# A change to a kernel

A Trainium2 kernel in Tile. Each change is traced through the code before it is run; then its result is given, and at the end why.

## The inputs

From the reference program:

~~~python
kernel_name = 'mk_xattn_ffn_d2_seqx_r4_4ac187'
~~~

The reference program's inputs, by name, type and shape:

~~~text
x: float32 [4, 1024, 256]
ctx_1024: float32 [4, 64, 256]
L0_xattn_conv_w: float32 [4, 256, 256]
L0_xattn_conv_b: float32 [256]
L0_ffn_routing_W: float32 [8, 256]
L0_ffn_expert_bias: float32 [8]
L0_ffn_sW1: float32 [256, 128]
L0_ffn_sb1: float32 [128]
L0_ffn_sW2: float32 [128, 256]
L0_ffn_sb2: float32 [256]
L0_ffn_rW1: float32 [8, 256, 128]
L0_ffn_rb1: float32 [8, 128]
L0_ffn_rW2: float32 [8, 128, 256]
L0_ffn_rb2: float32 [8, 256]
L1_xattn_Wq: float32 [256, 1024]
L1_xattn_bq: float32 [1024]
L1_xattn_Wk: float32 [256, 1024]
L1_xattn_bk: float32 [1024]
L1_xattn_Wv: float32 [256, 1024]
L1_xattn_bv: float32 [1024]
L1_xattn_Wo: float32 [1024, 256]
L1_xattn_bo: float32 [256]
L1_ffn_Wr: float32 [256, 8]
L1_ffn_W1: float32 [8, 256, 384]
L1_ffn_W2: float32 [8, 384, 256]
L1_ffn_W3: float32 [8, 256, 384]
~~~

## The kernel

This version passes the check below. Parts that the changes do not touch are left out, as marked.

~~~python
import math
from contextlib import ExitStack
import concourse.bass as bass
import concourse.tile as tile
from concourse import mybir
from concourse._compat import with_exitstack
from concourse.masks import make_identity
F32 = mybir.dt.float32
I32 = mybir.dt.int32
AF = mybir.ActivationFunctionType
ALU = mybir.AluOpType
AX = mybir.AxisListType
P = 128
B, T, D = 4, 1024, 256
NC = D // P
S = 64
GT = 4
GN = GT * P
E = 8
CONV = 512
RATE = 4
COMP = S // RATE
HEADS, HD = 16, 64
HP = HEADS // 2
HK = HEADS * S
HID = 384
NH = HID // P
EPS = 1e-5
OFF_M, OFF_VO = 0, NC * HK
OFF_W3, OFF_W2, EXPERT = NC * HID, 2 * NC * HID, 2 * NC * HID + NH * D
SLOT = max(OFF_VO + HP * D, 2 * EXPERT)
WHY = "worked out from counts, which cannot leave these bounds"
N = B * T
CAP = N + P
TILES = (2 * N + E * (P - 1)) // P
SPARE = TILES - 2 * N // P
ROWS = E * CAP + SPARE * P
EXTRA = (0, 4)
def interleave(main, side):
    for _ in main:
        next(side, None)
    for _ in side:
        pass
@with_exitstack
def kernel_body(
    ctx: ExitStack,
    tc: tile.TileContext,
    x: bass.AP,
# ... lines 49 to 73 left out
):
    nc = tc.nc
    const = ctx.enter_context(tc.tile_pool(name="const", bufs=1))
    xpool = ctx.enter_context(tc.tile_pool(name="xres", bufs=1))
    bigpool = ctx.enter_context(tc.tile_pool(name="big", bufs=1))
    small = ctx.enter_context(tc.tile_pool(name="small", bufs=2))
    ps_mm = ctx.enter_context(tc.tile_pool(name="ps_mm", bufs=6, space=bass.MemoryType.PSUM))
    ps_o = ctx.enter_context(tc.tile_pool(name="ps_o", bufs=2, space=bass.MemoryType.PSUM))
    route = ctx.enter_context(tc.tile_pool(name="route", bufs=1))
    w0_stack = ctx.enter_context(ExitStack())
    wpool = w0_stack.enter_context(tc.tile_pool(name="w0", bufs=1))
    a_stack = w0_stack.enter_context(ExitStack())
    work0 = a_stack.enter_context(tc.tile_pool(name="work0", bufs=2))
    big = bigpool.tile([P, B * SLOT], F32, tag="big", name="big")
    def att(b, lo, n, parts=slice(None)):
        at = b * SLOT + lo
        return big[parts, at : at + n]
    def spare(b, lo, n):
        return att(b, OFF_VO + lo, n)
    class Scratch:
        def __init__(self, b):
            self.b, self.at = b, 0
        def tile(self, shape, dtype, tag, name):
            dims = dict(zip("abc", shape[1:]))
            ap = spare(self.b, self.at, math.prod(dims.values()))[: shape[0]]
            self.at += math.prod(dims.values())
            return ap.rearrange(f"p ({' '.join(dims)}) -> p {' '.join(dims)}", **dims)
    def mm_tile(name):
        return ps_mm.tile([P, GN], F32, tag="mm", name=name)
    def o_tile(name):
        return ps_o.tile([P, D], F32, tag="o", name=name)
    xres = [[xpool.tile([P, GT, D], F32, tag=f"x{b}{h}", name=f"x_{b}_{h}") for h in range(2)] for b in range(B)]
    rows = x.rearrange("b (h j p) d -> b h p j d", h=2, p=P)
    xs_tiles = {}
    def load_group(b, h):
        xs = work0.tile([P, GT, D], F32, tag="xs", name=f"xs_{b}_{h}", bufs=3)
        lo, end = (COMP, CONV) if h == 0 else (CONV + S, T)
        full = (GT - 1) * P
        nc.sync.dma_start(xs[:, : GT - 1, :], x[b, lo : lo + full, :].rearrange("(j p) d -> p j d", p=P))
        nc.sync.dma_start(xs[: end - lo - full, GT - 1, :], x[b, lo + full : end, :])
        if h == 1:
            nc.sync.dma_start(xs[P - S :, GT - 1, :], mem[b])
        nc.sync.dma_start(xres[b][h], rows[b, h])
        xs_tiles[b, h] = xs
    l0_order = [(b, 1) for b in range(B)] + [(b, 0) for b in range(B)]
    for k in range(3):
        load_group(*l0_order[k])
    w1_0 = wpool.tile([P, E, NC, P], F32, tag="w1_0", name="w1_0")
    w2_0 = wpool.tile([P, E, D], F32, tag="w2_0", name="w2_0")
    b2_0 = wpool.tile([P, E, D], F32, tag="b2_0", name="b2_0")
    sw1 = work0.tile([P, NC, P], F32, tag="sw1", name="sw1", bufs=1)
    sw2 = work0.tile([P, D], F32, tag="sw2", name="sw2", bufs=1)
    sb2_r = work0.tile([1, D], F32, tag="sb2_r", name="sb2_r", bufs=1)
    b1_c = work0.tile([P, E + 1], F32, tag="b1_c", name="b1_c", bufs=1)
    sb1_c = b1_c[:, E:]
    rw_0 = work0.tile([P, NC, E], F32, tag="rw_0", name="rw_0", bufs=1)
    eb_0 = work0.tile([P, E], F32, tag="eb_0", name="eb_0", bufs=1)
# ... lines 131 to 136 left out
    ident = const.tile([P, P], F32, tag="ident", name="ident")
    make_identity(nc, ident)
    neg_half = const.tile([P, GT], F32, tag="neg_half", name="neg_half")
    nc.gpsimd.memset(neg_half, -0.5)
    half_c = const.tile([P, 2 * B * GT * 2], F32, tag="half_c", name="half_c")
    nc.gpsimd.memset(half_c, 0.5)
    before = const.tile([P, E, E], F32, tag="before", name="before")
# ... lines 144 to 146 left out
    wr_1 = const.tile([P, NC, E], F32, tag="wr_1", name="wr_1")
    nc.scalar.dma_start(wr_1, Wr.rearrange("(c p) e -> p c e", p=P))
    bo_bc = const.tile([P, D], F32, tag="bo_bc", name="bo_bc")
    nc.scalar.dma_start(bo_bc, bo.partition_broadcast(P))
    zeros_c = const.tile([P, D // 8], F32, tag="zeros", name="zeros")
    nc.gpsimd.memset(zeros_c, 0.0)
    zeros = zeros_c.unsqueeze(1).to_broadcast([P, 8, D // 8])
    ones = const.tile([P, P], F32, tag="ones", name="ones")
    nc.gpsimd.memset(ones, 1.0)
    tri = const.tile([P, P], F32, tag="tri", name="tri")
# ... lines 157 to 160 left out
    cap_c = const.tile([P, GT, E], F32, tag="cap_c", name="cap_c")
    for e in range(E):
        nc.gpsimd.memset(cap_c[:, :, e : e + 1], float(e * CAP))
    tile_i = const.tile([P, TILES], I32, tag="tile_i", name="tile_i")
    nc.gpsimd.iota(tile_i, [[1, TILES]], base=0, channel_multiplier=0)
    tile_n = const.tile([P, TILES], F32, tag="tile_n", name="tile_n")
    nc.gpsimd.tensor_copy(tile_n, tile_i)
    row_i = const.tile([P, 1], I32, tag="row_i", name="row_i")
    nc.gpsimd.iota(row_i, [[0, 1]], base=0, channel_multiplier=1)
    row_n = const.tile([P, 1], F32, tag="row_n", name="row_n")
    nc.gpsimd.tensor_copy(row_n, row_i)
    token_i = const.tile([P, 2 * B, GT], I32, tag="token_i", name="token_i")
    nc.gpsimd.iota(token_i.rearrange("p g j -> p (g j)"), [[P, 2 * B * GT]], base=0, channel_multiplier=1)
    last_rstd = []
    def ln_begin(src, parts, name):
        stats = small.tile([P, GT, 6], F32, tag="stats", name=f"stats_{name}")
        mv = small.tile([P, GT, 2], F32, tag="mv", name=f"mv_{name}", bufs=4)
        ve = small.tile([P, GT], F32, tag="ve", name=f"ve_{name}", bufs=4)
        rstd = small.tile([P, GT], F32, tag="rstd", name=f"rstd_{name}", bufs=4)
        n = len(parts)
        if min(parts) < P:
            nc.vector.memset(mv, 0.0)
        for j, p in enumerate(parts):
            nc.vector.bn_stats(stats[:p, j, :], src[:p, j, :])
            nc.vector.bn_aggr(mv[:p, j, :], stats[:p, j, :])
        nc.vector.tensor_scalar_add(ve[:, :n], mv[:, :n, 1], EPS)
        last_rstd.append(nc.gpsimd.tensor_tensor(rstd[:, :n], ve[:, :n], neg_half[:, :n], ALU.pow))
        return mv, rstd
    def ln_end(dst, src, parts, name, state, on_act=False):
        mv, rstd = state
        n = len(parts)
        if on_act:
            shift = small.tile([P, GT], F32, tag="shift", name=f"shift_{name}", bufs=4)
            nc.vector.scalar_tensor_tensor(shift[:, :n], mv[:, :n, 0], -1.0, rstd[:, :n], ALU.mult, ALU.mult)
            for j, p in enumerate(parts):
                nc.scalar.activation(
                    dst[:p, j, :], src[:p, j, :], AF.Identity, bias=shift[:p, j : j + 1], scale=rstd[:p, j : j + 1]
                )
            return
        for j, p in enumerate(parts):
            nc.vector.tensor_scalar(
                dst[:p, j, :], src[:p, j, :], mv[:p, j, 0:1], rstd[:p, j : j + 1], ALU.subtract, ALU.mult
            )
    def layernorm(dst, src, parts, name):
        ln_end(dst, src, parts, name, ln_begin(src, parts, name))
    def transposed(xn, name, pool, tag="xnT"):
        xnT = pool.tile([P, NC, GN], F32, tag=tag, name=f"xnT_{name}")
        for c in range(NC):
            tr = mm_tile(f"tr_{name}_{c}")
            for j in range(GT):
                nc.tensor.transpose(tr[:, j * P : (j + 1) * P], xn[:, j, c * P : (c + 1) * P], ident)
            nc.scalar.copy(xnT[:, c, :], tr)
        return xnT
    def gate_logits(xnT, w, name):
        ps = mm_tile(f"gl_{name}")
        for j in range(GT):
            for c in range(NC):
                nc.tensor.matmul(
                    ps[:, j * E : (j + 1) * E],
                    xnT[:, c, j * P : (j + 1) * P],
                    w[:, c, :],
                    start=(c == 0),
                    stop=(c == NC - 1),
                )
        return ps[:, : GT * E].rearrange("p (j e) -> p j e", e=E)
    def top2(a, name, each):
        gt = small.tile([P, GT, E, E], F32, tag="gt", name=f"gt_{name}", bufs=1)
        eq = small.tile([P, GT, E, E], F32, tag="eq", name=f"eq_{name}", bufs=1)
        sel = small.tile([P, GT, E], F32, tag="sel", name=f"sel_{name}")
# ... lines 230 to 239 left out
        return sel
    def unordered(inst, group):
        tc.declare_no_dep(inst.ins, group=group, reason="disjoint rows")
        tc.add_to_no_dep_group(group, inst.ins)
    class Layer:
        def __init__(self, n, offsets, pool):
            self.n, self.pool = n, pool
            self.extra = EXTRA[n]
            self.xsorted = tc.dram_tile([ROWS, D + self.extra], F32, name=f"xsorted{n}")
            if self.extra:
                self.pos = self.keep([P, TILES], "pos")
                self.pads = self.keep([P, self.extra], "pads")
                nc.gpsimd.memset(self.pads, 0.0)
            else:
                self.ysorted = tc.dram_tile([TILES * P, D], F32, name=f"ysorted{n}")
                self.yrow = self.keep([P, 2 * B, GT, 2], "yrow", I32)
            self.choice = self.keep([P, 2 * B, GT, 2, E], "choice")
            self.row_of = self.keep([P, 2 * B, GT, 2], "row_of")
            self.logit = self.keep([P, 2 * B, GT, 2], "logit")
            if n == 0:
                self.weight = self.keep([P, 2 * B, GT, 2], "weight")
            self.first, self.offset = self.keep([1, TILES], "first", I32), self.keep([1, TILES], "offset", I32)
            self.behind = self.keep([1, E], "behind", I32)
            self.taken = [self.keep([P, E], "taken")]
            nc.gpsimd.memset(self.taken[0], 0.0)
            self.last_off = sum(offsets)
            self.off_c = self.keep([1, E], "off_c")
            for e in range(E):
                nc.gpsimd.memset(self.off_c[:, e : e + 1], float((offsets + [0])[e]))
        def zero_spare(self):
            for k in range(SPARE):
                self.zero_rows(E * CAP + k * P)
        def keep(self, shape, name, dtype=F32):
            return self.pool.tile(shape, dtype, tag=f"{name}{self.n}", name=f"{name}{self.n}")
        def zero_rows(self, at):
            rows = self.xsorted[at : at + P, :] if isinstance(at, int) else self.xsorted[bass.ds(at, P), :]
            dma = nc.sync.dma_start(rows[:, :D].rearrange("p (k d) -> p k d", k=8), zeros)
            unordered(dma, f"scatter{self.n}")
            if self.extra:
                unordered(nc.sync.dma_start(rows[:, D:], self.pads), f"scatter{self.n}")
    def route_group(layer, g, lg, xn, name):
        each = layer.choice[:, g]
        sel = top2(lg, name, each)
        yield
        cum = small.tile([P, GT, E], F32, tag="cum", name=f"cum_{name}")
        total = layer.keep([P, E], f"taken_{g}_")
        taken = layer.taken[-1]
        nc.vector.tensor_copy(cum[:, 0, :], taken)
        for j in range(GT):
            nc.vector.tensor_tensor(cum[:, j + 1, :] if j < GT - 1 else total, cum[:, j, :], sel[:, j, :], ALU.add)
        layer.taken.append(total)
        l2 = small.tile([P, GT, 2, E], F32, tag="l2", name=f"l2_{name}", bufs=1)
        nc.vector.tensor_tensor(l2, each, lg.unsqueeze(2).to_broadcast([P, GT, 2, E]), ALU.mult)
        nc.vector.tensor_reduce(layer.logit[:, g], l2, AX.X, ALU.add)
        ps = o_tile(f"rank_{name}")[:, : GT * E]
        nc.tensor.matmul(ps, tri, sel.rearrange("p j e -> p (j e)"), start=True, stop=False)
        nc.tensor.matmul(ps, ones, cum.rearrange("p j e -> p (j e)"), start=False, stop=True)
        yield
        place = small.tile([P, GT, E], F32, tag="place", name=f"place_{name}")
        nc.vector.tensor_tensor(place, ps.rearrange("p (j e) -> p j e", e=E), cap_c, ALU.add)
        mine = small.tile([P, GT, 2, E], F32, tag="mine", name=f"mine_{name}", bufs=1)
        nc.vector.tensor_tensor(mine, each, place.unsqueeze(2).to_broadcast([P, GT, 2, E]), ALU.mult)
        nc.vector.tensor_reduce(layer.row_of[:, g], mine, AX.X, ALU.add)
        slot = small.tile([P, GT, 2], I32, tag="slot", name=f"slot_{name}", bufs=3)
        nc.vector.tensor_copy(slot, layer.row_of[:, g])
        yield
        for j in range(GT):
            with tc.issue_after(last_rstd[-1].ins):
                for k in range(2):
                    dma = nc.gpsimd.indirect_dma_start(
                        out=layer.xsorted,
                        out_offset=bass.IndirectOffsetOnAxis(ap=slot[:, j, k : k + 1], axis=0),
                        in_=xn[:, j, : D + layer.extra],
                        in_offset=None,
                    )
                    unordered(dma, f"scatter{layer.n}")
            yield
    def combine(layer, g, j, pool):
        xg = xres[g // 2][g % 2]
        for k in range(2):
            y = pool.tile([P, D], F32, tag="yk", name=f"yk{layer.n}_{g}{j}{k}", bufs=6)
            with tc.issue_after(last_rstd[-1].ins):
                nc.gpsimd.indirect_dma_start(
                    out=y,
                    out_offset=None,
                    in_=layer.ysorted,
                    in_offset=bass.IndirectOffsetOnAxis(ap=layer.yrow[:, g, j, k : k + 1], axis=0),
                )
            nc.vector.scalar_tensor_tensor(
                xg[:, j, :], y, layer.weight[:, g, j, k : k + 1], xg[:, j, :], ALU.mult, ALU.add
            )
    layer0 = Layer(0, [NC * P] * (E - 1), route)
    def expert_weights():
        lastrow = spare(1, 0, E * P).rearrange("p (e f) -> p e f", e=E)
        nc.sync.dma_start(lastrow, rW1[:, D - 1, :].partition_broadcast(P))
        for c in range(NC):
            nc.sync.dma_start(w1_0[:, :, c, :], rW1[:, c * P : (c + 1) * P, :].rearrange("e p f -> p e f"))
        tr = o_tile("b1r")[:E, :P]
        nc.tensor.transpose(tr, b1_c[:, :E], ident)
        b1r = spare(1, E * P, P)[:E]
        nc.scalar.copy(b1r, tr)
        yield
        nc.sync.dma_start(w2_0, rW2.rearrange("e p d -> p e d"))
        nc.sync.dma_start(b2_0, rb2.partition_broadcast(P))
        with tc.issue_after(last_rstd[-1].ins):
            for c in range(NC):
                nc.gpsimd.tensor_tensor(w1_0[:, :, c, :], w1_0[:, :, c, :], lastrow, ALU.subtract)
            nc.gpsimd.dma_start(w1_0[P - 1 :, :, NC - 1, :], b1r)
    def l0_memory(i):
        b, h = l0_order[i]
        xs = xs_tiles[b, h]
        parts = [P] * (GT - 1) + [P - COMP if h == 0 else P - S]
        state = ln_begin(xs, parts, f"m{i}")
        yield
        ln_end(xs, xs, parts, f"m{i}", state, on_act=True)
    def l0_norm(i):
        b, h = l0_order[i]
        xg, xs = xres[b][h], xs_tiles.pop((b, h))
        nc.vector.tensor_tensor(xg, xg, xs, ALU.add)
        xn = work0.tile([P, GT, D], F32, tag="xn", name=f"xn_a{i}", bufs=3)
        state = ln_begin(xg, [P] * GT, f"a{i}")
        yield
        ln_end(xn, xg, [P] * GT, f"a{i}", state, on_act=True)
        ready[0, i] = (xn, transposed(xn, f"a{i}", work0))
    def l0_logits(i):
        xn, xnT = ready.pop((0, i))
        gl = gate_logits(xnT, rw_0, f"a{i}")
        nc.gpsimd.memset(xn[:, :, D - 1 :], 1.0)
        ps = mm_tile(f"h_a{i}")
        for c in range(NC):
            nc.tensor.matmul(ps, sw1[:, c, :], xnT[:, c, :], start=(c == 0), stop=(c == NC - 1))
        sig = work0.tile([P, GN], F32, tag="sig", name=f"sig_a{i}")
        nc.scalar.activation(sig, ps, AF.Sigmoid, bias=sb1_c)
        ready[0, i] = (xn, gl, ps, sig)
    def l0_route(i):
        b, h = l0_order[i]
        xn, gl, ps, sig = ready.pop((0, i))
        lg = small.tile([P, GT, E], F32, tag="lg", name=f"lg_a{i}")
        nc.vector.tensor_tensor(lg, gl, eb_0.unsqueeze(1).to_broadcast([P, GT, E]), ALU.add)
        hT = work0.tile([P, GN], F32, tag="hT", name=f"hT_a{i}")
        nc.vector.scalar_tensor_tensor(hT, ps, sb1_c, sig, ALU.add, ALU.mult)
        ready[0, i] = hT
        yield
        yield from route_group(layer0, 2 * b + h, lg, xn, f"a{i}")
    def l0_shared(i):
        b, h = l0_order[i]
        xg, hT = xres[b][h], ready.pop((0, i))
# ... lines 387 to 395 left out
        for po, both in sums:
            yield
            nc.vector.tensor_tensor(both, po, both, ALU.add)
    def l0_weights():
        n = 2 * B * GT * 2
        lg = layer0.logit.rearrange("p g j k -> p (g j k)")
        w = layer0.weight.rearrange("p g j k -> p (g j k)")
        na, g, s, z, q = (small.tile([P, n], F32, tag=t, name=f"{t}_w", bufs=1) for t in ("na", "g", "s", "z", "q"))
        nc.vector.scalar_tensor_tensor(na, lg, -1.0, lg, ALU.mult, ALU.min)
        nc.scalar.activation(g, na, AF.Sigmoid)
        nc.vector.tensor_scalar(s, g, -1.0, 2.0, ALU.mult, ALU.add)
        nc.vector.reciprocal(s, s)
        nc.vector.tensor_tensor(s, s, g, ALU.mult)
        nc.vector.tensor_tensor(z, s, s, ALU.mult)
        nc.vector.tensor_scalar(q, z, 1.0 / 17.0, None, ALU.mult)
        for k in range(15, 1, -2):
            nc.vector.scalar_tensor_tensor(q, q, 1.0 / k, z, ALU.add, ALU.mult)
        nc.vector.scalar_tensor_tensor(q, q, 1.0, s, ALU.add, ALU.mult)
        nc.vector.tensor_scalar(na, lg, 0.0, None, ALU.max)
        nc.vector.scalar_tensor_tensor(q, q, 2.0, na, ALU.mult, ALU.add)
        nc.gpsimd.tensor_tensor(w, q, half_c, ALU.pow)
    def load_values(tab, i, n, top, engines):
        _, vals = nc.values_load_multi_w_load_instructions(
            tab[:, i : i + n], engines=engines, min_val=0, max_val=top, skip_runtime_bounds_check_because=WHY
        )
        return {i + k: v for k, v in enumerate(vals)}
    PE, DVE, SP = mybir.EngineType.PE, mybir.EngineType.DVE, mybir.EngineType.SP
    def l0_tiles(pool, table):
        first, offset = table
        step = 8
        rows, offs = {}, {}
        w1 = w1_0.rearrange("p e c f -> p (e c f)")
        w2 = w2_0.rearrange("p e d -> p (e d)")
        b2 = b2_0.rearrange("p e d -> p (e d)")
        pairs = [range(i, min(i + 2, TILES)) for i in range(0, TILES, 2)]
        def fetch(q):
            i = pairs[q][0]
            if i % step == 0:
                n = min(step, TILES - i)
                rows.update(load_values(first, i, n, ROWS - P, [SP]))
                offs.update(load_values(offset, i, n, layer0.last_off, [PE, DVE]))
            xt = pool.tile([P, 2, D], F32, tag="xt", name=f"xt0_{q}", bufs=5)
            for k, i in enumerate(pairs[q]):
                nc.sync.dma_start(xt[:, k, :], layer0.xsorted[bass.ds(rows[i], P), :])
            return xt
        def turn(q, xt):
            n = len(pairs[q])
            tr = mm_tile(f"xtr0_{q}")
            for k in range(n):
                for c in range(NC):
                    at = (k * NC + c) * P
                    nc.tensor.transpose(tr[:, at : at + P], xt[:, k, c * P : (c + 1) * P], ident)
            xT = pool.tile([P, 2, NC, P], F32, tag="xT", name=f"xT0_{q}", bufs=3)
            nc.scalar.copy(xT[:, :n].rearrange("p k c t -> p (k c t)"), tr[:, : n * D])
            return xT
        def up(q, xT):
            n = len(pairs[q])
            ps = o_tile(f"h0_{q}")[:, : n * P]
            for k, i in enumerate(pairs[q]):
                for c in range(NC):
                    w = w1[:, bass.ds(offs[i] + c * P, P)]
# ... lines 457 to 459 left out
            sig = pool.tile([P, 2 * P], F32, tag="usig", name=f"usig0_{q}")
            u = pool.tile([P, 2 * P], F32, tag="u", name=f"u0_{q}")
# ... lines 462 to 464 left out
        def down(q, u):
            n = len(pairs[q])
            tr = o_tile(f"utr0_{q}")[:, : n * P]
            for k in range(n):
                nc.tensor.transpose(tr[:, k * P : (k + 1) * P], u[:, k * P : (k + 1) * P], ident)
            uT = pool.tile([P, 2 * P], F32, tag="uT", name=f"uT0_{q}")
            nc.scalar.copy(uT[:, : n * P], tr)
            return uT
        def out_(q, uT):
            n = len(pairs[q])
            po = mm_tile(f"yo0_{q}")
            y = pool.tile([P, 2, D], F32, tag="y", name=f"y0_{q}", bufs=3)
            for k, i in enumerate(pairs[q]):
                nc.tensor.matmul(
                    po[:, k * D : (k + 1) * D],
                    uT[:, k * P : (k + 1) * P],
                    w2[:, bass.ds(offs[i], D)],
                    start=True,
                    stop=True,
                )
            for k, i in enumerate(pairs[q]):
                nc.vector.tensor_tensor(y[:, k, :], po[:, k * D : (k + 1) * D], b2[:, bass.ds(offs[i], D)], ALU.add)
            at = pairs[q][0] * P
            dst = layer0.ysorted[at : at + n * P, :].rearrange("(k p) d -> p k d", p=P)
            nc.sync.dma_start(dst, y[:, :n, :])
        ahead, last = 4, len(pairs)
        xts = {q: fetch(q) for q in range(ahead)}
        xTs = {q: turn(q, xts.pop(q)) for q in range(2)}
        uTs = {}
        for q in range(last + 1):
            if q + ahead < last:
                xts[q + ahead] = fetch(q + ahead)
            if q < last:
                u = up(q, xTs.pop(q))
            if q > 0:
                out_(q - 1, uTs.pop(q - 1))
            if q + 2 < last:
                xTs[q + 2] = turn(q + 2, xts.pop(q + 2))
            if q < last:
                uTs[q] = down(q, u)
    def project(ctxT, w, bT, dst, name):
        for pr in range(HP):
            ps = mm_tile(f"{name}_{pr}")[:, :D]
            for c in range(NC):
                nc.tensor.matmul(
                    ps, w[:, c, pr * P : (pr + 1) * P], ctxT[:, c, :], start=(c == 0), stop=(c == NC - 1)
                )
            nc.scalar.activation(dst[:, pr, :], ps, AF.Identity, bias=bT[:, pr : pr + 1])
            yield
    def setup_keys(pool, ctxT, wk, wq, biases):
        kT = pool.tile([P, HP, B * S], F32, tag="kvT", name="kT")
        yield from project(ctxT, wk, biases[:, 1, :], kT, "k")
        last = pool.tile([P, HP, 1], F32, tag="last", name="last")
# ... lines 518 to 539 left out
    def setup_values(pool, ctxT, wv, wo, biases):
        vT = pool.tile([P, HP, B * S], F32, tag="kvT", name="vT")
# ... lines 542 to 564 left out
    def at_prep(pool, b, h):
        name = f"b{b}{h}"
        xg = xres[b][h]
        xn = pool.tile([P, GT, D], F32, tag="xn", name=f"xn_{name}")
        layernorm(xn, xg, [P] * GT, name)
        nc.vector.memset(xn[:, :, D - 1 :], 1.0)
        yield
        ready[1, b, h] = transposed(xn, name, pool)
    def at_scores(pool, b, h, j):
        name = f"{b}{h}{j}"
        xnT = ready[1, b, h]
        L = pool.tile([P, HEADS, S], F32, tag="L", name=f"L_{name}", bufs=5)
        mx = small.tile([P, HEADS], F32, tag="mx", name=f"mx_{name}", bufs=4)
        sm = small.tile([P, HEADS], F32, tag="sm", name=f"sm_{name}", bufs=4)
        for half in range(2):
# ... lines 580 to 602 left out
    def at_normalise(L, sm):
        nc.vector.reciprocal(sm, sm)
        nc.vector.tensor_tensor(L, L, sm.unsqueeze(2).to_broadcast([P, HEADS, S]), ALU.mult)
    def at_turn(pool, b, h, j, L):
        name = f"{b}{h}{j}"
        pT = pool.tile([P, HP, P], F32, tag="pT", name=f"pT_{name}")
        for half in range(2):
            tr = mm_tile(f"pt_{name}_{half}")
            for k in range(GT):
                pr = half * GT + k
                nc.tensor.transpose(tr[:, k * P : (k + 1) * P], L[:, 2 * pr : 2 * pr + 2, :], ident)
            nc.scalar.copy(pT[:, half * GT : (half + 1) * GT, :], tr.rearrange("p (k t) -> p k t", k=GT))
        return pT
    def at_out(b, h, j, pT):
        xg = xres[b][h]
        po = o_tile(f"ao_{b}{h}{j}")
        for pr in range(HP):
            nc.tensor.matmul(
                po,
                pT[:, pr, :],
                att(b, OFF_VO + pr * D, D),
                start=(pr == 0),
                stop=(pr == HP - 1),
            )
        nc.vector.tensor_tensor(xg[:, j, :], po, xg[:, j, :], ALU.add)
    def load_experts(n):
        for i in range(2):
            e = 2 * n + i
            def part(lo, k, f):
                at = n * SLOT + i * EXPERT + lo
                return big[:, at : at + k * f].rearrange("p (c f) -> p c f", f=f)
            nc.sync.dma_start(part(0, NC, HID), W1[e].rearrange("(c p) f -> p c f", p=P))
            nc.sync.dma_start(part(OFF_W3, NC, HID), W3[e].rearrange("(c p) f -> p c f", p=P))
            nc.sync.dma_start(part(OFF_W2, NH, D), W2[e].rearrange("(k p) d -> p k d", p=P))
    def l1_route(pool, b, h):
        name = f"c{b}{h}"
        xg = xres[b][h]
        g = 2 * b + h
        xn = pool.tile([P, GT, D + layer1.extra], F32, tag="xnr", name=f"xnr_{name}")
        layernorm(xn[:, :, :D], xg, [P] * GT, name)
        nc.sync.dma_start(acc[g * GN : (g + 1) * GN, :].rearrange("(j p) d -> p j d", p=P), xg)
        yield
        xnT = transposed(xn, name, pool, "xnrT")
        yield
        lg = small.tile([P, GT, E], F32, tag="lg", name=f"lg_{name}")
        nc.vector.tensor_copy(lg, gate_logits(xnT, wr_1, name))
        yield
        scatter = route_group(layer1, g, lg, xn, name)
        for _ in range(3):
            next(scatter)
        ex, lk = xn[:, :, D:], layer1.logit[:, g]
        w = small.tile([P, GT, 2], F32, tag="w", name=f"w_{name}")
        nc.vector.tensor_copy(ex[:, :, 0].bitcast(I32), token_i[:, g])
        nc.vector.tensor_copy(ex[:, :, 1], layer1.row_of[:, g, :, 0])
        nc.vector.tensor_tensor(w[:, :, 1], lk[:, :, 1], lk[:, :, 0], ALU.subtract)
        nc.scalar.activation(w[:, :, 1], w[:, :, 1], AF.Exp)
        nc.vector.tensor_scalar(w[:, :, 0], w[:, :, 1], 1.0, None, ALU.add)
        nc.vector.reciprocal(w[:, :, 0], w[:, :, 0])
        nc.vector.tensor_tensor(ex[:, :, 2], w[:, :, 1], w[:, :, 0], ALU.mult)
        nc.vector.tensor_tensor(ex[:, :, 3], w[:, :, 0], ex[:, :, 2], ALU.subtract)
        yield from scatter
    def tile_table(layer, pool):
        ps = o_tile("counts")[:, :E]
        nc.tensor.matmul(ps, ones, layer.taken[-1], start=True, stop=True)
        count = pool.tile([P, E], F32, tag="count", name="count")
        nc.vector.tensor_copy(count, ps)
        behind_f = pool.tile([1, E], F32, tag="behind_f", name="behind_f")
        behind = layer.behind
        nc.vector.tensor_tensor(behind_f, count[:1], cap_c[:1, 0, :], ALU.add)
        nc.vector.tensor_copy(behind, behind_f)
        for v in load_values(behind, 0, E, E * CAP - P, [SP]).values():
            layer.zero_rows(v)
        tiles_of = pool.tile([P, E], F32, tag="tiles_of", name="tiles_of")
        more = pool.tile([P, E, N // P], F32, tag="more", name="more")
# ... lines 677 to 681 left out
        begins = pool.tile([P, E], F32, tag="begins", name="begins")
        parts = P if layer.extra else 1
        ends = pool.tile([parts, E], F32, tag="ends", name="ends")
        upto = pool.tile([P, E, E], F32, tag="upto", name="upto")
# ... lines 686 to 688 left out
        past = pool.tile([parts, TILES, E], F32, tag="past", name="past")
# ... lines 690 to 695 left out
        skip = pool.tile([parts, E], F32, tag="skip", name="skip")
        nc.vector.tensor_scalar(skip, tiles_of[:parts], -float(P), float(CAP), ALU.mult, ALU.add)
        prod = pool.tile([parts, TILES, E], F32, tag="prod", name="prod")
        tab = pool.tile([parts, TILES], F32, tag="tab", name="tab")
# ... lines 700 to 704 left out
        off = pool.tile([1, TILES], F32, tag="off", name="off")
# ... lines 706 to 715 left out
        shift = pool.tile([P, E], F32, tag="shift", name="shift")
        nc.vector.scalar_tensor_tensor(shift, begins, float(P), cap_c[:, 0, :], ALU.mult, ALU.subtract)
        k = 2 * B * GT * 2
        moved = pool.tile([P, k, E], F32, tag="moved", name="moved")
        at = pool.tile([P, k], F32, tag="at", name="at")
        nc.vector.tensor_tensor(
            moved,
            layer.choice.rearrange("p g j k e -> p (g j k) e"),
            shift.unsqueeze(1).to_broadcast([P, k, E]),
            ALU.mult,
        )
        nc.vector.tensor_reduce(at, moved, AX.X, ALU.add)
        nc.vector.tensor_tensor(
            layer.yrow.rearrange("p g j k -> p (g j k)"), at, layer.row_of.rearrange("p g j k -> p (g j k)"), ALU.add
        )
    def l1_tiles(pool, table):
        first, offset = table
        step = 8
        rows, offs, exs = {}, {}, {}
        def fetch(i):
            if i % step == 0:
                n = min(step, TILES - i)
                rows.update(load_values(first, i, n, ROWS - P, [SP]))
                offs.update(load_values(offset, i, n, layer1.last_off, [PE]))
            xt = pool.tile([P, D + layer1.extra], F32, tag="xt", name=f"xt_{i}", bufs=8)
            nc.sync.dma_start(xt, layer1.xsorted[bass.ds(rows[i], P), :])
            return xt
        def turn(i, xt):
            exs[i] = xt[:, D:]
            tr = mm_tile(f"xtr_{i}")[:, :D]
            for c in range(NC):
                nc.tensor.transpose(tr[:, c * P : (c + 1) * P], xt[:, c * P : (c + 1) * P], ident)
            xT = pool.tile([P, NC, P], F32, tag="xT", name=f"xT_{i}")
            nc.scalar.copy(xT.rearrange("p c t -> p (c t)"), tr)
            return xT
        def up(i, xT):
            ps_h, ps_g = mm_tile(f"h_{i}")[:, :HID], mm_tile(f"g_{i}")[:, :HID]
            for ps, lo in ((ps_h, 0), (ps_g, OFF_W3)):
                for c in range(NC):
                    w = big[:, bass.ds(offs[i] + lo + c * HID, HID)]
                    nc.tensor.matmul(ps, xT[:, c, :], w, start=(c == 0), stop=(c == NC - 1))
            sig = pool.tile([P, HID], F32, tag="usig", name=f"usig_{i}")
            u = pool.tile([P, HID], F32, tag="u", name=f"u_{i}")
            nc.scalar.activation(sig, ps_h, AF.Sigmoid)
            nc.vector.tensor_tensor(u, ps_h, sig, ALU.mult)
            nc.vector.tensor_tensor(u, u, ps_g, ALU.mult)
            return u
        def down(i, u):
            tr = mm_tile(f"utr_{i}")[:, :HID]
            for k in range(NH):
                nc.tensor.transpose(tr[:, k * P : (k + 1) * P], u[:, k * P : (k + 1) * P], ident)
            uT = pool.tile([P, NH, P], F32, tag="uT", name=f"uT_{i}")
            nc.scalar.copy(uT.rearrange("p k t -> p (k t)"), tr)
            return uT
        def out_(i, uT):
            po = o_tile(f"yo_{i}")
            ex = exs.pop(i)
            wt = small.tile([P, 2], F32, tag="wt", name=f"wt_{i}", bufs=3)
            nc.vector.scalar_tensor_tensor(
                wt[:, :1], ex[:, 1:2], layer1.pos[:, i : i + 1], ex[:, 3:4], ALU.is_equal, ALU.mult
            )
            nc.vector.tensor_tensor(wt[:, 1:], wt[:, :1], ex[:, 2:3], ALU.add)
            for k in range(NH):
                w = big[:, bass.ds(offs[i] + OFF_W2 + k * D, D)]
                nc.tensor.matmul(po, uT[:, k, :], w, start=(k == 0), stop=(k == NH - 1))
            y = pool.tile([P, D], F32, tag="y", name=f"y_{i}", bufs=4)
            nc.vector.tensor_scalar(y, po, wt[:, 1:], None, ALU.mult)
            nc.gpsimd.indirect_dma_start(
                out=acc,
                out_offset=bass.IndirectOffsetOnAxis(ap=ex[:, :1].bitcast(I32), axis=0),
                in_=y,
                in_offset=None,
                compute_op=ALU.add,
            )
        ahead = 3
        xts = {i: fetch(i) for i in range(ahead)}
        xTs = {0: turn(0, xts.pop(0))}
        us, uTs = {}, {}
        for i in range(TILES + 1):
            if i + ahead < TILES:
                xts[i + ahead] = fetch(i + ahead)
            if i < TILES:
                us[i] = up(i, xTs.pop(i))
            if i > 0:
                out_(i - 1, uTs.pop(i - 1))
            if i + 1 < TILES:
                xTs[i + 1] = turn(i + 1, xts.pop(i + 1))
# ... lines 803 to 805 left out
    order = [(b, h) for b in range(B) for h in range(2)]
    setup_stack = ctx.enter_context(ExitStack())
    sp = setup_stack.enter_context(tc.tile_pool(name="setup", bufs=1, side="right"))
    def kv_weight(w, name):
        t = spare(B - 1, 0, NC * HK).rearrange("p (c f) -> p c f", c=NC)
        nc.sync.dma_start(t, w.rearrange("(c p) f -> p c f", p=P))
        return t
    def qo_weight(w, name):
        t = sp.tile([P, HP, D], F32, tag="wqo", name=name)
        nc.sync.dma_start(t, w.rearrange("(g p) d -> p g d", p=P))
        return t
    def setup():
        biases = sp.tile([P, 3, HP], F32, tag="biases", name="biases")
        for i, bT in enumerate((bqT, bkT, bvT)):
            nc.sync.dma_start(biases[:, i, :], bT)
        cn = sp.tile([P, 2, D], F32, tag="kvT", name="cn")
# ... lines 822 to 824 left out
        ctxT = sp.tile([P, NC, B * S], F32, tag="ctxT", name="ctxT")
# ... lines 826 to 853 left out
        po = o_tile("comp_ps")
# ... lines 855 to 865 left out
    def step(gen):
        return next(gen, None)
    def fill(n):
        for _ in range(n):
            if not held:
                held.extend(k for k in [next(also)] if k)
    conv, experts = compress(), expert_weights()
    groups = len(l0_order)
    with tc.manual_schedule(engines={mybir.EngineType.DVE, mybir.EngineType.PE}):
# ... lines 875 to 878 left out
        for i in range(groups):
# ... lines 880 to 911 left out
            if i > 0:
                for _ in behind:
                    pass
            behind = route_i
        for _ in behind:
            pass
        while not held:
            fill(1)
    a_stack.close()
    with tc.tile_pool(name="tiles0", bufs=2) as lp:
        table = tile_table(layer0, Scratch(0))
        ends = next(table)
        for _ in table:
            pass
        l0_tiles(lp, ends)
        for _ in also:
            pass
        l0_weights()
    w0_stack.close()
    setup_stack.close()
    route1 = ctx.enter_context(tc.tile_pool(name="route1", bufs=1))
    layer1 = Layer(1, [EXPERT + (SLOT - 2 * EXPERT if e % 2 else 0) for e in range(E - 1)], route1)
    acc = tc.dram_tile([N + P, D], F32, name="acc")
    nc.gpsimd.iota(layer1.pads[:, :1].bitcast(I32), [[0, 1]], base=N, channel_multiplier=1)
    nc.gpsimd.memset(layer1.pads[:, 1:2], -1.0)
    layer1.zero_spare()
    tp = ctx.enter_context(tc.tile_pool(name="table", bufs=1, side="right"))
    with tc.tile_pool(name="att", bufs=2) as ap:
        tiles = [(b, h, j) for b, h in order for j in range(GT)]
        groups = len(order)
        lag = 2
        def feed(g):
            b, h = order[g]
            for half in range(2):
                for j in range(2):
                    combine(layer0, 2 * b + h, 2 * half + j, ap)
                yield
            yield from at_prep(ap, b, h)
        feeds = [feed(g) for g in range(groups)]
        routes = [l1_route(ap, b, h) for b, h in order]
        def go(gens, g):
            if 0 <= g < groups:
                next(gens[g], None)
        with tc.manual_schedule(engines={mybir.EngineType.PE, mybir.EngineType.Activation}):
            for _ in feeds[0]:
                pass
            go(feeds, 1)
            pending = []
# ... lines 960 to 991 left out
            for g in range(groups):
                for _ in routes[g]:
                    pass
    with tc.tile_pool(name="l1", bufs=2) as lp:
        l1_tiles(lp, next(tile_table(layer1, tp)))
    rows = out.rearrange("b t d -> (b t) d")
    for g in range(2 * B):
        at = slice(g * GN, (g + 1) * GN)
        nc.sync.dma_start(rows[at], acc[at, :])
def kernel(**inputs):
    import numpy as _np
    import concourse.bacc as _bacc
    from concourse.bass_utils import run_bass_kernel_spmd as _run
    a = {k: _np.asarray(v) for k, v in inputs.items()}
    def columns(v):
        return v.reshape(-1, P).T
    laid = {
        "x": a["x"],
        "mem": a["ctx_1024"],
        "conv_w": a["L0_xattn_conv_w"],
        "conv_b": a["L0_xattn_conv_b"],
        "routing_wT": a["L0_ffn_routing_W"].T,
        "expert_bias": a["L0_ffn_expert_bias"],
        "sW1": a["L0_ffn_sW1"],
        "sW2": a["L0_ffn_sW2"],
        "rW1": a["L0_ffn_rW1"],
        "rW2": a["L0_ffn_rW2"],
        "b1T": _np.concatenate([a["L0_ffn_rb1"], a["L0_ffn_sb1"][None]]).T,
        "sb2": a["L0_ffn_sb2"],
        "rb2": a["L0_ffn_rb2"],
        "WqT": a["L1_xattn_Wq"].T,
        "bqT": columns(a["L1_xattn_bq"]),
        "Wk": a["L1_xattn_Wk"],
        "bkT": columns(a["L1_xattn_bk"]),
        "Wv": a["L1_xattn_Wv"],
        "bvT": columns(a["L1_xattn_bv"]),
        "Wo": a["L1_xattn_Wo"],
        "bo": a["L1_xattn_bo"],
        "Wr": a["L1_ffn_Wr"],
        "W1": a["L1_ffn_W1"],
        "W2": a["L1_ffn_W2"],
        "W3": a["L1_ffn_W3"],
    }
    nc = _bacc.Bacc("TRN2", target_bir_lowering=False, num_devices=1)
    arrays, args = {}, []
    for name, v in laid.items():
        v = _np.ascontiguousarray(v)
        arrays[f"in_{name}_dram"] = v
        args.append(
            nc.dram_tensor(f"in_{name}_dram", v.shape, mybir.dt.from_np(v.dtype), kind="ExternalInput").ap()
        )
    args.append(nc.dram_tensor("out_0_dram", (B, T, D), F32, kind="ExternalOutput").ap())
    with tile.TileContext(nc) as tc:
        kernel_body(tc, *args)
    r = _run(nc, [arrays], core_ids=[0])
    return r.results[0]["out_0_dram"]
~~~

## The check

Each version is built for the chip and then run in the instruction-level simulator with its race detector on. The run must end, and the outputs must be finite and agree with the reference within bounds. A version can fail by a data race, a semaphore race, a deadlock, NaN or inf, wrong values, a read of memory that it has not written, or a refusal by the build. The simulator fills memory that was never written with NaN and refuses most reads of bytes that still belong to an earlier tile. Tile gives a tile its slot at its first write; tiles of one tag take their slots in the order in which the code first writes them, while other ready work may be reordered; a deadlock over slots is found when the kernel is built.

## Change 1, to the kernel above

~~~diff
--- before.py
+++ after.py
@@ -35,7 +35,7 @@
 TILES = (2 * N + E * (P - 1)) // P
 SPARE = TILES - 2 * N // P
 ROWS = E * CAP + SPARE * P
-EXTRA = (0, 4)
+EXTRA = (2, 0)
 def interleave(main, side):
     for _ in main:
         next(side, None)
@@ -104,6 +104,7 @@
         return ps_o.tile([P, D], F32, tag="o", name=name)
     xres = [[xpool.tile([P, GT, D], F32, tag=f"x{b}{h}", name=f"x_{b}_{h}") for h in range(2)] for b in range(B)]
     rows = x.rearrange("b (h j p) d -> b h p j d", h=2, p=P)
+    orows = out.rearrange("b (h j p) d -> b h p j d", h=2, p=P)
     xs_tiles = {}
     def load_group(b, h):
         xs = work0.tile([P, GT, D], F32, tag="xs", name=f"xs_{b}_{h}", bufs=3)
@@ -171,6 +172,8 @@
     nc.gpsimd.tensor_copy(row_n, row_i)
     token_i = const.tile([P, 2 * B, GT], I32, tag="token_i", name="token_i")
     nc.gpsimd.iota(token_i.rearrange("p g j -> p (g j)"), [[P, 2 * B * GT]], base=0, channel_multiplier=1)
+    token_2 = const.tile([P, 2 * B, GT], F32, tag="token_2", name="token_2")
+    nc.gpsimd.tensor_scalar(token_2, token_i, 2.0, None, ALU.mult)
     last_rstd = []
     def ln_begin(src, parts, name):
         stats = small.tile([P, GT, 6], F32, tag="stats", name=f"stats_{name}")
@@ -256,8 +259,7 @@
             self.choice = self.keep([P, 2 * B, GT, 2, E], "choice")
             self.row_of = self.keep([P, 2 * B, GT, 2], "row_of")
             self.logit = self.keep([P, 2 * B, GT, 2], "logit")
-            if n == 0:
-                self.weight = self.keep([P, 2 * B, GT, 2], "weight")
+            self.weight = self.keep([P, 2 * B, GT, 2], "weight")
             self.first, self.offset = self.keep([1, TILES], "first", I32), self.keep([1, TILES], "offset", I32)
             self.behind = self.keep([1, E], "behind", I32)
             self.taken = [self.keep([P, E], "taken")]
@@ -302,6 +304,8 @@
         nc.vector.tensor_reduce(layer.row_of[:, g], mine, AX.X, ALU.add)
         slot = small.tile([P, GT, 2], I32, tag="slot", name=f"slot_{name}", bufs=3)
         nc.vector.tensor_copy(slot, layer.row_of[:, g])
+        if layer is layer0:
+            nc.vector.tensor_copy(xn[:, :, D + 1], layer.row_of[:, g, :, 0])
         yield
         for j in range(GT):
             with tc.issue_after(last_rstd[-1].ins):
@@ -314,21 +318,37 @@
                     )
                     unordered(dma, f"scatter{layer.n}")
             yield
-    def combine(layer, g, j, pool):
+    def combine(g, j, pool):
+        xg = xres[g // 2][g % 2]
+        y = pool.tile([P, 2, D], F32, tag="yk", name=f"yk_{g}{j}", bufs=6)
+        at = 2 * (g * GN + j * P)
+        nc.sync.dma_start(y, ytok[at : at + 2 * P, :].rearrange("(p k) d -> p k d", k=2))
+        for k in range(2):
+            nc.vector.scalar_tensor_tensor(
+                xg[:, j, :], y[:, k, :], layer0.weight[:, g, j, k : k + 1], xg[:, j, :], ALU.mult, ALU.add
+            )
+    def combine1(g, j, pool):
         xg = xres[g // 2][g % 2]
         for k in range(2):
-            y = pool.tile([P, D], F32, tag="yk", name=f"yk{layer.n}_{g}{j}{k}", bufs=6)
+            y = pool.tile([P, D], F32, tag="yk", name=f"yk1_{g}{j}{k}", bufs=6)
             with tc.issue_after(last_rstd[-1].ins):
                 nc.gpsimd.indirect_dma_start(
                     out=y,
                     out_offset=None,
-                    in_=layer.ysorted,
-                    in_offset=bass.IndirectOffsetOnAxis(ap=layer.yrow[:, g, j, k : k + 1], axis=0),
+                    in_=layer1.ysorted,
+                    in_offset=bass.IndirectOffsetOnAxis(ap=layer1.yrow[:, g, j, k : k + 1], axis=0),
                 )
             nc.vector.scalar_tensor_tensor(
-                xg[:, j, :], y, layer.weight[:, g, j, k : k + 1], xg[:, j, :], ALU.mult, ALU.add
+                xg[:, j, :], y, layer1.weight[:, g, j, k : k + 1], xg[:, j, :], ALU.mult, ALU.add
             )
     layer0 = Layer(0, [NC * P] * (E - 1), route)
+    nc.gpsimd.memset(layer0.pads[:, :1], float(4 * (N + TILES * P)))
+    nc.gpsimd.memset(layer0.pads[:, 1:], -1.0)
+    ytok = tc.dram_tile([2 * N + TILES * P, D], F32, name="ytok")
+    beyond_i = const.tile([P, TILES], I32, tag="beyond_i", name="beyond_i")
+    nc.gpsimd.iota(beyond_i, [[P, TILES]], base=2 * N, channel_multiplier=1)
+    beyond = const.tile([P, TILES], F32, tag="beyond", name="beyond")
+    nc.gpsimd.tensor_copy(beyond, beyond_i)
     def expert_weights():
         lastrow = spare(1, 0, E * P).rearrange("p (e f) -> p e f", e=E)
         nc.sync.dma_start(lastrow, rW1[:, D - 1, :].partition_broadcast(P))
@@ -356,15 +376,17 @@
         b, h = l0_order[i]
         xg, xs = xres[b][h], xs_tiles.pop((b, h))
         nc.vector.tensor_tensor(xg, xg, xs, ALU.add)
-        xn = work0.tile([P, GT, D], F32, tag="xn", name=f"xn_a{i}", bufs=3)
+        xn = work0.tile([P, GT, D + layer0.extra], F32, tag="xn", name=f"xn_a{i}", bufs=3)
         state = ln_begin(xg, [P] * GT, f"a{i}")
         yield
-        ln_end(xn, xg, [P] * GT, f"a{i}", state, on_act=True)
+        ln_end(xn[:, :, :D], xg, [P] * GT, f"a{i}", state, on_act=True)
         ready[0, i] = (xn, transposed(xn, f"a{i}", work0))
     def l0_logits(i):
         xn, xnT = ready.pop((0, i))
         gl = gate_logits(xnT, rw_0, f"a{i}")
-        nc.gpsimd.memset(xn[:, :, D - 1 :], 1.0)
+        b, h = l0_order[i]
+        nc.gpsimd.memset(xn[:, :, D - 1 : D], 1.0)
+        nc.gpsimd.tensor_copy(xn[:, :, D], token_2[:, 2 * b + h])
         ps = mm_tile(f"h_a{i}")
         for c in range(NC):
             nc.tensor.matmul(ps, sw1[:, c, :], xnT[:, c, :], start=(c == 0), stop=(c == NC - 1))
@@ -434,12 +456,18 @@
                 n = min(step, TILES - i)
                 rows.update(load_values(first, i, n, ROWS - P, [SP]))
                 offs.update(load_values(offset, i, n, layer0.last_off, [PE, DVE]))
-            xt = pool.tile([P, 2, D], F32, tag="xt", name=f"xt0_{q}", bufs=5)
+            xt = pool.tile([P, 2, D + layer0.extra], F32, tag="xt", name=f"xt0_{q}", bufs=7)
             for k, i in enumerate(pairs[q]):
                 nc.sync.dma_start(xt[:, k, :], layer0.xsorted[bass.ds(rows[i], P), :])
             return xt
         def turn(q, xt):
             n = len(pairs[q])
+            i = pairs[q][0]
+            to = small.tile([P, 2], F32, tag="to", name=f"to_{q}", bufs=2)
+            dest[q] = small.tile([P, 2], I32, tag="dest", name=f"dest_{q}", bufs=4)
+            nc.vector.tensor_tensor(to[:, :n], xt[:, :n, D + 1], layer0.pos[:, i : i + n], ALU.not_equal)
+            nc.vector.tensor_tensor(to[:, :n], to[:, :n], xt[:, :n, D], ALU.add)
+            nc.vector.tensor_tensor(dest[q][:, :n], to[:, :n], beyond[:, i : i + n], ALU.min)
             tr = mm_tile(f"xtr0_{q}")
             for k in range(n):
                 for c in range(NC):
@@ -473,7 +501,7 @@
         def out_(q, uT):
             n = len(pairs[q])
             po = mm_tile(f"yo0_{q}")
-            y = pool.tile([P, 2, D], F32, tag="y", name=f"y0_{q}", bufs=3)
+            y = pool.tile([P, 2, D], F32, tag="y", name=f"y0_{q}", bufs=6)
             for k, i in enumerate(pairs[q]):
                 nc.tensor.matmul(
                     po[:, k * D : (k + 1) * D],
@@ -484,9 +512,15 @@
                 )
             for k, i in enumerate(pairs[q]):
                 nc.vector.tensor_tensor(y[:, k, :], po[:, k * D : (k + 1) * D], b2[:, bass.ds(offs[i], D)], ALU.add)
-            at = pairs[q][0] * P
-            dst = layer0.ysorted[at : at + n * P, :].rearrange("(k p) d -> p k d", p=P)
-            nc.sync.dma_start(dst, y[:, :n, :])
+            for k in range(n):
+                dma = nc.gpsimd.indirect_dma_start(
+                    out=ytok,
+                    out_offset=bass.IndirectOffsetOnAxis(ap=dest[q][:, k : k + 1], axis=0),
+                    in_=y[:, k, :],
+                    in_offset=None,
+                )
+                unordered(dma, "ytok")
+        dest = {}
         ahead, last = 4, len(pairs)
         xts = {q: fetch(q) for q in range(ahead)}
         xTs = {q: turn(q, xts.pop(q)) for q in range(2)}
@@ -638,9 +672,8 @@
         name = f"c{b}{h}"
         xg = xres[b][h]
         g = 2 * b + h
-        xn = pool.tile([P, GT, D + layer1.extra], F32, tag="xnr", name=f"xnr_{name}")
-        layernorm(xn[:, :, :D], xg, [P] * GT, name)
-        nc.sync.dma_start(acc[g * GN : (g + 1) * GN, :].rearrange("(j p) d -> p j d", p=P), xg)
+        xn = pool.tile([P, GT, D], F32, tag="xnr", name=f"xnr_{name}")
+        layernorm(xn, xg, [P] * GT, name)
         yield
         xnT = transposed(xn, name, pool, "xnrT")
         yield
@@ -650,16 +683,12 @@
         scatter = route_group(layer1, g, lg, xn, name)
         for _ in range(3):
             next(scatter)
-        ex, lk = xn[:, :, D:], layer1.logit[:, g]
-        w = small.tile([P, GT, 2], F32, tag="w", name=f"w_{name}")
-        nc.vector.tensor_copy(ex[:, :, 0].bitcast(I32), token_i[:, g])
-        nc.vector.tensor_copy(ex[:, :, 1], layer1.row_of[:, g, :, 0])
+        w, lk = layer1.weight[:, g], layer1.logit[:, g]
         nc.vector.tensor_tensor(w[:, :, 1], lk[:, :, 1], lk[:, :, 0], ALU.subtract)
         nc.scalar.activation(w[:, :, 1], w[:, :, 1], AF.Exp)
         nc.vector.tensor_scalar(w[:, :, 0], w[:, :, 1], 1.0, None, ALU.add)
         nc.vector.reciprocal(w[:, :, 0], w[:, :, 0])
-        nc.vector.tensor_tensor(ex[:, :, 2], w[:, :, 1], w[:, :, 0], ALU.mult)
-        nc.vector.tensor_tensor(ex[:, :, 3], w[:, :, 0], ex[:, :, 2], ALU.subtract)
+        nc.vector.tensor_tensor(w[:, :, 1], w[:, :, 1], w[:, :, 0], ALU.mult)
         yield from scatter
     def tile_table(layer, pool):
         ps = o_tile("counts")[:, :E]
@@ -731,17 +760,16 @@
     def l1_tiles(pool, table):
         first, offset = table
         step = 8
-        rows, offs, exs = {}, {}, {}
+        rows, offs = {}, {}
         def fetch(i):
             if i % step == 0:
                 n = min(step, TILES - i)
                 rows.update(load_values(first, i, n, ROWS - P, [SP]))
                 offs.update(load_values(offset, i, n, layer1.last_off, [PE]))
-            xt = pool.tile([P, D + layer1.extra], F32, tag="xt", name=f"xt_{i}", bufs=8)
+            xt = pool.tile([P, D], F32, tag="xt", name=f"xt_{i}", bufs=4)
             nc.sync.dma_start(xt, layer1.xsorted[bass.ds(rows[i], P), :])
             return xt
         def turn(i, xt):
-            exs[i] = xt[:, D:]
             tr = mm_tile(f"xtr_{i}")[:, :D]
             for c in range(NC):
                 nc.tensor.transpose(tr[:, c * P : (c + 1) * P], xt[:, c * P : (c + 1) * P], ident)
@@ -769,24 +797,12 @@
             return uT
         def out_(i, uT):
             po = o_tile(f"yo_{i}")
-            ex = exs.pop(i)
-            wt = small.tile([P, 2], F32, tag="wt", name=f"wt_{i}", bufs=3)
-            nc.vector.scalar_tensor_tensor(
-                wt[:, :1], ex[:, 1:2], layer1.pos[:, i : i + 1], ex[:, 3:4], ALU.is_equal, ALU.mult
-            )
-            nc.vector.tensor_tensor(wt[:, 1:], wt[:, :1], ex[:, 2:3], ALU.add)
             for k in range(NH):
                 w = big[:, bass.ds(offs[i] + OFF_W2 + k * D, D)]
                 nc.tensor.matmul(po, uT[:, k, :], w, start=(k == 0), stop=(k == NH - 1))
-            y = pool.tile([P, D], F32, tag="y", name=f"y_{i}", bufs=4)
-            nc.vector.tensor_scalar(y, po, wt[:, 1:], None, ALU.mult)
-            nc.gpsimd.indirect_dma_start(
-                out=acc,
-                out_offset=bass.IndirectOffsetOnAxis(ap=ex[:, :1].bitcast(I32), axis=0),
-                in_=y,
-                in_offset=None,
-                compute_op=ALU.add,
-            )
+            y = pool.tile([P, D], F32, tag="y", name=f"y_{i}", bufs=3)
+            nc.vector.tensor_copy(y, po)
+            nc.sync.dma_start(layer1.ysorted[i * P : (i + 1) * P, :], y)
         ahead = 3
         xts = {i: fetch(i) for i in range(ahead)}
         xTs = {0: turn(0, xts.pop(0))}
@@ -920,10 +936,7 @@
     a_stack.close()
     with tc.tile_pool(name="tiles0", bufs=2) as lp:
         table = tile_table(layer0, Scratch(0))
-        ends = next(table)
-        for _ in table:
-            pass
-        l0_tiles(lp, ends)
+        l0_tiles(lp, next(table))
         for _ in also:
             pass
         l0_weights()
@@ -931,11 +944,7 @@
     setup_stack.close()
     route1 = ctx.enter_context(tc.tile_pool(name="route1", bufs=1))
     layer1 = Layer(1, [EXPERT + (SLOT - 2 * EXPERT if e % 2 else 0) for e in range(E - 1)], route1)
-    acc = tc.dram_tile([N + P, D], F32, name="acc")
-    nc.gpsimd.iota(layer1.pads[:, :1].bitcast(I32), [[0, 1]], base=N, channel_multiplier=1)
-    nc.gpsimd.memset(layer1.pads[:, 1:2], -1.0)
     layer1.zero_spare()
-    tp = ctx.enter_context(tc.tile_pool(name="table", bufs=1, side="right"))
     with tc.tile_pool(name="att", bufs=2) as ap:
         tiles = [(b, h, j) for b, h in order for j in range(GT)]
         groups = len(order)
@@ -944,7 +953,7 @@
             b, h = order[g]
             for half in range(2):
                 for j in range(2):
-                    combine(layer0, 2 * b + h, 2 * half + j, ap)
+                    combine(2 * b + h, 2 * half + j, ap)
                 yield
             yield from at_prep(ap, b, h)
         feeds = [feed(g) for g in range(groups)]
@@ -992,12 +1001,16 @@
             for g in range(groups):
                 for _ in routes[g]:
                     pass
-    with tc.tile_pool(name="l1", bufs=2) as lp:
-        l1_tiles(lp, next(tile_table(layer1, tp)))
-    rows = out.rearrange("b t d -> (b t) d")
-    for g in range(2 * B):
-        at = slice(g * GN, (g + 1) * GN)
-        nc.sync.dma_start(rows[at], acc[at, :])
+    with tc.tile_pool(name="table", bufs=1) as tp, tc.tile_pool(name="l1", bufs=2) as lp:
+        table = tile_table(layer1, tp)
+        ends = next(table)
+        for _ in table:
+            pass
+        l1_tiles(lp, ends)
+        for b, h in order:
+            for j in range(GT):
+                combine1(2 * b + h, j, lp)
+            nc.sync.dma_start(orows[b, h], xres[b][h])
 def kernel(**inputs):
     import numpy as _np
     import concourse.bacc as _bacc
~~~

### Trace

1. Hunks in order.
 - `EXTRA = (2, 0)`: layer 0 rows grow to 258 floats, layer 1 rows shrink to 256.
 - `orows`: a view of `out`.
 - `token_2`: F32 const from `token_i` times 2.
 - `Layer`: `weight` kept for both layers; `pos`/`pads` move to layer 0, `ysorted`/`yrow` to layer 1.
 - `route_group`: DVE writes `xn[:, :, D + 1]`.
 - `combine` reads DRAM `ytok` on the SP queue; `combine1` gathers `layer1.ysorted`.
 - New pad memsets, `ytok`, `beyond_i`, `beyond`.
 - `l0_norm`/`l0_logits`: wider `xn`, column D filled on Pool.
 - `l0_tiles`: `xt` 7 slots, new `to` (2) and `dest` (4), `y` 6 slots, indirect scatter to `ytok`.
 - `l1_route`, `l1_tiles`: `acc`, `exs`, `wt` removed; plain store to `ysorted`.
 - Tail: table pool moves, `combine1`, store to `orows`.

2. Are all 258 columns of a scattered row written? `in_=xn[:, j, : D + layer.extra]` reads 0..257. Columns 0..255 come from `ln_end(xn[:, :, :D], ...)`, column 255 is overwritten by `memset(xn[:, :, D - 1 : D], 1.0)`, 256 by the Pool copy of `token_2[:, 2 * b + h]` ([P, 4] on both sides), 257 by `tensor_copy(xn[:, :, D + 1], layer.row_of[:, g, :, 0])`, written before the yield ahead of the scatters. The narrowed memset no longer runs over columns 256 and 257. Nothing is unwritten.

3. Does the new DVE write close a cycle over the three `xn` slots under the manual DVE order? The scatter already waits for `slot`, the DVE instruction just in front. Besides `row_of`, which DVE writes just before, the copy needs only a tile that ACT has already written, so it adds an edge between instructions already in that order. No cycle follows.

4. Pads. `Layer.__init__` memsets `pads` to 0, then column 0 gets 4*(4096+71*128) = 52736 and column 1 gets -1. TILES = 9208//128 = 71, so that value is right. `zero_rows` stores `rows[:, D:]` from `pads`, [P, 2] on both sides. The pad memsets stand directly after the construction of `layer0`, so no later caller of `zero_spare` precedes them; the call for layer 0 is on left-out lines.

5. Destination arithmetic. Token = 512g + 128j + p, from the iota step P over (g j). First tile, a real row: `not_equal` gives 0 if its xsorted row equals the k=0 row, else 1; adding 2*token gives at most 8191. `beyond` is 8192 + 128i + p, at least 8192, so `min` keeps the row. A pad row: -1 differs from `pos`, 52737, and min gives `beyond`: 8192 for tile 0 row 0, 12672 for tile 35 row 0, 17279 for tile 70 row 127. `ytok` has 8192 + 9088 = 17280 rows, so the last one fits. All numbers are exact in fp32 and the output is I32.

6. Is `pos` filled for layer 0 before `turn`? Its writer is on left-out lines of `tile_table`. The former layer 1 used only `next(tile_table(layer1, tp))` and read `layer1.pos` with the same meaning, so the fill lies before the first yield; the printed `parts = P if layer.extra else 1` now makes `parts` 128 for layer 0. `Scratch(0)` has 2560 floats (4608 - 2048); the printed tiles before the yield come to about 1650, with `past` and `prod` at 568 each. Raising `parts` to 128 adds partitions, not columns. How the unseen lines use `Scratch` for `pos` is not judged.

7. Could two scatters in group "ytok" hit one row? Each (token, k) appears once in xsorted, giving 2*token+k once; pad targets are distinct per (i, p). The Trainium skill's DMA page says duplicate indices in one DMA lose data and that nothing orders DMAs between engines; disjoint rows need neither guarantee. The reader `combine` is not in the group, so Tile makes it wait for the writers. It reads rows 2*(512g+128j) onward as "(p k) d", which is 2*token+k; every row 0..8191 is written.

8. Slots in `l0_tiles`. There are 36 pairs; the last has n=1. `dest` at q=0: turns 0 and 1 done, then turn 2; at q: `out_(q-1)` frees q-1 before `turn(q+2)` writes. Live at most q, q+1, q+2, within four. `xt`: at most q+2..q+4 are waiting, seven slots. At q=35 no fetch or turn happens; at q=36 only `out_(35)` runs, with `dest[35]` from q=33. In the last pair `xt[:, :1]` and `dest[:, :1]` alone are touched. `dest = {}` is bound before the first call of `turn`. No slot wait goes backwards.

9. Operand rules: `not_equal`, `add`, `min` run on DVE with both inputs in SBUF, starting at partition 0, so the different-quadrant hang named by the skill's VectorE page cannot arise. The Pool `tensor_scalar` and copies touch SBUF only. `tensor_copy(y, po)` reads PSUM from DVE, which is allowed.

10. Space, tiles0 phase, in bytes: big 73728, xres 32768, const about 4896, w0 24576, small about 6432, route about 4064, setup at least 18560, tiles0 14560+6144+6144+12288 = 39136. Sum about 204160, against about 208 KiB. In the work0 phase: 165024 + about 44288 = 209312, slack about 3,500 less any left-out tile. Growth there is small: const 704, pos and pads net 64, small about 96, `xn` 96 = 960. The passing version stood near 208350. Left-out tiles keep this from closing completely. Att phase: `yk` grows 6144 while the table pool of roughly 7 KiB leaves; about 199700 in printed tiles.

11. Layer 1. `xn` has 256 columns, `extra` 0, and xsorted rows match. Weights: w1 = e, w0 = 1/(1+e), then w1 = e*w0; `combine1` uses `layer1.weight[:, g, j, k]`. `yrow` is produced because the tail drains `table` before `l1_tiles`. `ysorted[i * P : (i + 1) * P]` for i = 0..70 fills every row before the gathers, which depend on the tile. `xt` with 4 slots: at step i, i+1, i+2, i+3 are live. `y` is released by its store.

12. Removed `acc`: its copy of `xg` provided the residual. Now `combine1` adds into `xres[b][h]`, which still holds it, and `orows[b, h]` is [p, j, d], token h*512 + j*128 + p, the same layout as `rows`. Every `b, h` is stored. `combine1` modifies `xres` only after `l1_route` has read it.

13. Weighing. No certain fault was found. The riskiest new access is the `ytok` scatter by `dest`; `nc.vector.tensor_tensor(dest[q][:, :n], to[:, :n], beyond[:, i : i + n], ALU.min)` keeps rows unique and in bounds. What remains is space in the work0 or tiles0 phase with left-out tiles, which would be a build refusal. The forecast is a pass.

Verdict before the run: it passes the check (chance of passing: 80 in 100).

### Result

The version passed the check. It also gave the right result on a Trainium2 chip.

## Why change 1 passed

A near version failed with a data race:

~~~text
RaceCondition: Single-core race (core 0)
WRITE(ytok_197) without proper synchronization with prior op WRITE(ytok_197) that updates DMASW3_49 to 288, but this WRITE only waited on DMASW3_49 >= 272. Both are SDMA packets (numbered per (queue, engine) ring, over the whole run, in the order their producers registered them): prior is packet #139 on SWDGE queue 0 (qPoolDynamic) engine 2; current is packet #140 on SWDGE queue 0 (qPoolDynamic) engine 0: different SDMA engines of one queue, and nothing but a waited semaphore orders packets across engines. Remedy: wait the earlier DMA's semaphore before issuing the later one, or keep every pac [cut]
[cut]
~~~

From that version to this one:

~~~diff
--- before.py
+++ after.py
@@ -343,7 +343,11 @@
             )
     layer0 = Layer(0, [NC * P] * (E - 1), route)
-    nc.gpsimd.tensor_scalar(layer0.pads[:, :1], row_n, 2.0, float(2 * N), ALU.mult, ALU.add)
+    nc.gpsimd.memset(layer0.pads[:, :1], float(4 * (N + TILES * P)))
     nc.gpsimd.memset(layer0.pads[:, 1:], -1.0)
-    ytok = tc.dram_tile([2 * (N + P), D], F32, name="ytok")
+    ytok = tc.dram_tile([2 * N + TILES * P, D], F32, name="ytok")
+    beyond_i = const.tile([P, TILES], I32, tag="beyond_i", name="beyond_i")
+    nc.gpsimd.iota(beyond_i, [[P, TILES]], base=2 * N, channel_multiplier=1)
+    beyond = const.tile([P, TILES], F32, tag="beyond", name="beyond")
+    nc.gpsimd.tensor_copy(beyond, beyond_i)
     def expert_weights():
         lastrow = spare(1, 0, E * P).rearrange("p (e f) -> p e f", e=E)
@@ -463,5 +467,6 @@
             dest[q] = small.tile([P, 2], I32, tag="dest", name=f"dest_{q}", bufs=4)
             nc.vector.tensor_tensor(to[:, :n], xt[:, :n, D + 1], layer0.pos[:, i : i + n], ALU.not_equal)
-            nc.vector.tensor_tensor(dest[q][:, :n], to[:, :n], xt[:, :n, D], ALU.add)
+            nc.vector.tensor_tensor(to[:, :n], to[:, :n], xt[:, :n, D], ALU.add)
+            nc.vector.tensor_tensor(dest[q][:, :n], to[:, :n], beyond[:, i : i + n], ALU.min)
             tr = mm_tile(f"xtr0_{q}")
             for k in range(n):
~~~

The likeliest break was the scatter into `ytok`. Its writes are declared mutually independent by `unordered(dma, "ytok")`, so two writes to one row would have no order.

Real rows go to 2*token+k, each once. There are 71*128 - 8192 = 896 pad rows. A pad row carries 52736 and -1, so `to` becomes 52737, and `nc.vector.tensor_tensor(dest[q][:, :n], to[:, :n], beyond[:, i : i + n], ALU.min)` sends it to 8192 + 128i + p. That row is its own and lies inside the 17280 rows.

The near version gave each pad row `row_n` times 2 plus 8192, plus 1 from `not_equal`. Only 128 targets existed, 8193 to 8447, for 896 pads, so rows repeated between DMAs. Its message fits this: `WRITE(ytok_197)` against `WRITE(ytok_197)`, two packets on SWDGE queue 0, engines 2 and 0, the later having waited only for 272 of 288. The message names neither the instructions nor the row, but only the scatters in `out_` write `ytok`, and only pad rows share a target.

The deciding rule is the DMA page's, and the message repeats it: nothing but a waited semaphore orders DMAs across engines. The declaration is sound only for disjoint rows.

The trace in hindsight. Step 7, with the arithmetic of step 5, decided it: pad targets are distinct per tile and partition, so the unordered group is sound.

Step 10 is false in "small about 96": `to` and `dest` add 192 padded bytes, but `wt` (96) and the old `w` (64) both leave, so the growth is 32. The printed tiles of `small` come to 6368, not 6432, and the whole growth is 896, not 960; the work0 sum is 209248, with about 3,600 of slack.

Step 6 rested on left-out lines of `tile_table` for the filling of `pos`, and step 4 on the unseen call of `zero_spare` for layer 0. The pass settles both, and the space left open in step 10.

To carry over. When scatters are declared independent because their rows are disjoint, compute the destination of padding rows too, over all tiles: a dump area smaller than the count of pad rows makes two unordered writes land on one row.
